# Embedding lookup, two-layer field-interaction network and MLP for 2048 samples

A Trainium2 kernel in raw Bass, and a series of changes to it. Each change is traced through the code, then its result is given.

The kernel works through 16 tiles of 128 samples, each cut into four chunks of 32, with one instruction stream per engine and explicit semaphores. GpSimd gathers most embedding rows, while a one-hot matmul looks up eleven fields; TensorE transposes the rows, which ScalarE copies into `eT`, and SP copies shifted field ranges into `bases`. For each chunk VectorE multiplies pairs of bases into `products`, ScalarE rounds them into `product_hi`, VectorE forms the remainder `product_lo`, and TensorE contracts both with split weights into `x1_ps` in four groups. The result is transposed, combined with `e_diag` into `G`, and contracted with `w1T` into `z2`; a three-layer MLP then yields `y`, which SP stores. Counting semaphores such as `product_ready`, `hi_ready`, `lo_ready` and `contracted` advance by one per group and guard both the filling and the reuse of each buffer.

## The inputs

The reference program's inputs, by name, type and shape:

~~~text
dense_ctx: float32 [2048, 16]
ids: int32 [2048, 39]
tbl_0: float32 [1000, 16]
tbl_1: float32 [1000, 16]
tbl_2: float32 [125000, 16]
tbl_3: float32 [12500, 16]
tbl_4: float32 [12500, 16]
tbl_5: float32 [1000, 16]
tbl_6: float32 [125000, 16]
tbl_7: float32 [12500, 16]
tbl_8: float32 [125000, 16]
tbl_9: float32 [12500, 16]
tbl_10: float32 [1000, 16]
tbl_11: float32 [1250, 16]
tbl_12: float32 [125000, 16]
tbl_13: float32 [125000, 16]
tbl_14: float32 [1000, 16]
tbl_15: float32 [12500, 16]
tbl_16: float32 [125000, 16]
tbl_17: float32 [1000, 16]
tbl_18: float32 [1250, 16]
tbl_19: float32 [1250, 16]
tbl_20: float32 [125000, 16]
tbl_21: float32 [125000, 16]
tbl_22: float32 [12500, 16]
tbl_23: float32 [12500, 16]
tbl_24: float32 [1000, 16]
tbl_25: float32 [1000, 16]
tbl_26: float32 [125000, 16]
tbl_27: float32 [1250, 16]
tbl_28: float32 [125000, 16]
tbl_29: float32 [125000, 16]
tbl_30: float32 [12500, 16]
tbl_31: float32 [12500, 16]
tbl_32: float32 [1000, 16]
tbl_33: float32 [125000, 16]
tbl_34: float32 [1000, 16]
tbl_35: float32 [125000, 16]
tbl_36: float32 [12500, 16]
tbl_37: float32 [1000, 16]
tbl_38: float32 [12500, 16]
W_top1: float32 [272, 512]
b_top1: float32 [512]
W_top2: float32 [512, 256]
b_top2: float32 [256]
W_top3: float32 [256, 1]
L0_rec_W0: float32 [128, 1521]
L0_rec_W1: float32 [128, 4992]
~~~

## The kernel

This version passes the check below.

~~~python
import numpy as np
import concourse.bass as bass
from concourse import mybir
from contextlib import ExitStack
F = 39
D = 16
B = 2048
H = 128
KT = (F + 1) // 2
ROWS = F
CYCLE = F
FO = F + 1
TB = 128
TILES = B // TB
CB = 32
COLS = CB * D
CPT = TB // CB
CHUNKS = B // CB
HALF = 2 * COLS
HALVES = CHUNKS // 2
Q = COLS // 128
QB = CB // Q
ET = 4
DPB = D // ET
H1, H2 = 512, 256
M1, M2 = H1 // 128, H2 // 128
GAP = 32
E_SLOTS = 2
RG = 4
KR = 128 // RG
RB = QB // RG
HB = TB // 2
VOCAB, VK = 1000, 8
VP = VOCAB // VK
SETS = (((0, 5, 10), (1,)), ((14, 24, 34),), ((17, 25), (32, 37)))
LOOKED = tuple(f for parts in SETS for part in parts for f in part)
GATHERED = tuple(f for f in range(F) if f not in LOOKED)
NS = len(LOOKED)
SET_FIRST = tuple(sum(len(p) for q in SETS[:n] for p in q) for n in range(len(SETS) + 1))
SET_MAX = max(SET_FIRST[n + 1] - SET_FIRST[n] for n in range(len(SETS)))
STARTS = ((0, 0, 0), (1, 2, 3), (6, 12, 7), (31, 23, 22))
MIXED = (0, 13)
BASES = STARTS + (MIXED,)
PAIRS = ((0, 1), (0, 2), (0, 3), (0, 4), (1, 2), (1, 3), (2, 3))
NT = len(PAIRS)
R = 3 * F
LOOK_AT = (2, 3, 0)
E_AT = ((1, 1), (1, 2), (1, 3), (2, 0))
GROUPS = ((0, 1, 2, 0), (0, 3, 2, 2), (1, 2, 2, 4), (2, 3, 1, 6))
NG = len(GROUPS)
LOADS = sum(map(len, BASES))
LAYER1 = ((5, 5, 3, 3), (0, 0, 0, 2), (1, 3, 1, 1), (4, 4, 3, 4))
def after(engine, semaphore, value):
    if value > 0:
        engine.wait_ge(semaphore, value)
def tile_rows(k):
    return len(BASES[PAIRS[k][1]]) * F
def layer1_step(c, p):
    order = [(n, m) for n in (1, 2, 3, 0) for m in range(4)]
    first = 0
    for n, m in order:
        if (n, m) == (c, p):
            return range(first, first + LAYER1[c][p])
        first += LAYER1[n][m]
def weight_runs():
    for k, (a, b) in enumerate(PAIRS):
        for n in range(len(BASES[b])):
            shift = (BASES[b][n] - BASES[a][n]) % F
            start = BASES[a][n]
            if shift >= KT:
                shift, start = F - shift, BASES[b][n]
            yield n * F, k, start, shift, F - start
            if start:
                yield n * F + F - start, k, 0, shift, start
def cin_tower(nc, dense_t, ids, tables, w_top1, b_top1, w_top2, b_top2, w_top3, w0, w1,
              select, identity, e_scratch, out):
    f32, f32r, i32, bf16 = mybir.dt.float32, mybir.dt.float32r, mybir.dt.int32, mybir.dt.bfloat16
    ALU = mybir.AluOpType
    ACT = mybir.ActivationFunctionType
    rows_scratch = e_scratch.rearrange("b d x -> (b d x)")[0:B * D * FO].rearrange("(b d f) -> b d f", d=D, f=FO)
    runs = list(weight_runs())
    ctx = ExitStack()
    with ctx:
        def sb(name, shape, dt=f32):
            return ctx.enter_context(nc.sbuf_tensor(name, shape, dt))
        def ps(name, shape, dt=f32):
            return ctx.enter_context(nc.psum_tensor(name, shape, dt))
        def sem(name):
            return ctx.enter_context(nc.semaphore(name))
        ident = sb("ident", [128, 128])
        w0_hi = sb("w0_hi", [R, NT, H], f32r)
        w0_lo = sb("w0_lo", [R, NT, H], f32r)
        w1T = sb("w1T", [H, F, H])
        wt1_cin = sb("wt1_cin", [128, 2, H1])
        wt1_dense = sb("wt1_dense", [3 * GAP, H1], f32r)
        wt2 = sb("wt2", [128, M1, H2])
        wt3 = sb("wt3", [128, M2])
        bias1 = sb("bias1", [128, M1])
        bias2 = sb("bias2", [128, M2])
        dense_now = sb("dense_now", [3 * GAP, TB])
        dense_parts = sb("dense_parts", [3 * GAP, TB], f32r)
        row_number = sb("row_number", [128, 1])
        k_number = sb("k_number", [128, VK])
        numbers_i = sb("numbers_i", [128, 1 + VK], i32)
        id_row = sb("id_row", [128, TILES, NS])
        id_turned = sb("id_turned", [128, 2, TB], bf16)
        id_spread = sb("id_spread", [VP, NS, TB], bf16)
        id_k = sb("id_k", [128, NS, TILES])
        tab = sb("tab", [VP, NS, VK * D])
        one_hot = [sb(f"one_hot{n}", [VP, SET_MAX, TB]) for n in range(2)]
        k_mask = sb("k_mask", [128, NS, VK])
        masked = sb("masked", [128, SET_MAX, VK, D])
        ids_sb = sb("ids_sb", [128, TILES, F], i32)
        e_rows = [sb(f"e_rows{n}", [128, F * D]) for n in range(E_SLOTS)]
        e_d = sb("e_d", [128, D, 2 * F + 1])
        eT = sb("eT", [2 * F, TB, D])
        bases = [sb(f"bases{n}", [R, len(BASES), HALF]) for n in range(2)]
        products = sb("products", [R, NT, COLS])
        product_hi = sb("product_hi", [R, NT, COLS], f32r)
        product_lo = sb("product_lo", [R, NT, COLS], f32r)
        x1 = sb("x1", [H, COLS])
        x1T = sb("x1T", [128, Q, H])
        e_diag = [sb(f"e_diag{n}", [128, RB, Q, FO]) for n in range(2)]
        G = sb("G", [H, FO, 2 * TB])
        z2 = sb("z2", [H, TB])
        h1 = sb("h1", [128, M1, TB])
        h2 = sb("h2", [128, M2, TB])
        y = sb("y", [1, TB])
        id_scratch = nc.dram_tensor("id_scratch", (TILES, NS, TB), bf16, kind="Internal").ap()
        staging = G[:, :, :].rearrange("p f b -> p (f b)")
        w0_both = staging[0:R, 0:2 * NT * H].rearrange("p (a k h) -> p a k h", a=2, k=NT)
        w0_sum = w0_both[:, 0, :, :]
        wt1_dense_f = staging[0:3 * GAP, 2 * NT * H:2 * NT * H + H1]
        id_part = staging[:, 2 * NT * H + H1:2 * NT * H + H1 + 2 * NS * TILES].bitcast(i32).rearrange("p (a t s) -> p a t s", a=2, s=NS)
        x1_ps = ps("x1_ps", [H, COLS])
        x1T_ps = ps("x1T_ps", [128, COLS])
        aux_ps = ps("aux_ps", [128, COLS])
        g_ps = [ps(f"g_ps{n}", [128, Q, RB, FO]) for n in range(RG)]
        z2_ps = ps("z2_ps", [128, TB])
        mlp_ps = x1T_ps[:, :].rearrange("p (m b) -> p m b", b=TB)
        ident_loaded = sem("ident_loaded")
        ids_loaded = [sem(f"ids_loaded{n}") for n in range(2)]
        zeroed = sem("zeroed")
        w0_loaded = sem("w0_loaded")
        w0_step = sem("w0_step")
        w0_split = sem("w0_split")
        w1_loaded = sem("w1_loaded")
        wt1_dense_loaded = sem("wt1_dense_loaded")
        wt1_dense_split = sem("wt1_dense_split")
        tab_loaded = sem("tab_loaded")
        numbers_made = sem("numbers_made")
        id_parts_made = sem("id_parts_made")
        lookup_ready = sem("lookup_ready")
        id_turned_in_ps = sem("id_turned_in_ps")
        id_turned_ready = sem("id_turned_ready")
        id_stored = sem("id_stored")
        id_spread_ready = sem("id_spread_ready")
        one_hot_ready = sem("one_hot_ready")
        k_mask_ready = sem("k_mask_ready")
        looked_in_ps = sem("looked_in_ps")
        masked_ready = sem("masked_ready")
        looked_up = sem("looked_up")
        dense_loaded = sem("dense_loaded")
        dense_hi_ready = sem("dense_hi_ready")
        dense_split = sem("dense_split")
        mlp_loaded = sem("mlp_loaded")
        gathered = [sem(f"gathered{n}") for n in range(E_SLOTS)]
        e_d_ready = sem("e_d_ready")
        e_stored = sem("e_stored")
        eT_in_ps = sem("eT_in_ps")
        eT_ready = sem("eT_ready")
        bases_ready = [sem(f"bases_ready{n}") for n in range(2)]
        product_ready = sem("product_ready")
        hi_ready = sem("hi_ready")
        lo_ready = sem("lo_ready")
        contracted = sem("contracted")
        x1_ready = sem("x1_ready")
        x1T_in_ps = sem("x1T_in_ps")
        x1T_ready = sem("x1T_ready")
        e_diag_ready = [sem(f"e_diag_ready{n}") for n in range(2)]
        e_diag_zeroed = sem("e_diag_zeroed")
        g_in_ps = sem("g_in_ps")
        g_ready = sem("g_ready")
        z2_in_ps = sem("z2_in_ps")
        z2_ready = sem("z2_ready")
        h1_in_ps = sem("h1_in_ps")
        h1_ready = sem("h1_ready")
        h2_in_ps = sem("h2_in_ps")
        h2_ready = sem("h2_ready")
        y_in_ps = sem("y_in_ps")
        y_ready = sem("y_ready")
        y_stored = sem("y_stored")
        block = ctx.enter_context(nc.Block())
        @block.sync
        def _(sp):
            def store_e(t):
                sp.wait_ge(e_d_ready, t + 1)
                sp.dma_start(rows_scratch[t * TB:(t + 1) * TB, :, :], e_d[:, :, F:2 * F + 1]).then_inc(e_stored, 16)
            def load_bases(u):
                sp.wait_ge(eT_ready, u // 2 * ET + (u % 2 + 1) * (ET // 2))
                after(sp, product_ready, (u - 1) * 2 * NG)
                half = eT[:, :, :].rearrange("r b d -> r (b d)")[:, u % 2 * HALF:(u % 2 + 1) * HALF]
                for a, starts in enumerate(BASES):
                    for n, start in enumerate(starts):
                        sp.dma_start(bases[u % 2][n * F:(n + 1) * F, a, :],
                                     half[start:start + F, :]).then_inc(bases_ready[u % 2], 16)
            def spread(g):
                sp.wait_ge(e_stored, (g // CPT + 1) * 16)
                sp.wait_ge(e_diag_zeroed, 2)
                after(sp, g_in_ps, RG * (g - 1))
                rows = rows_scratch[g * CB:(g + 1) * CB, :, :].rearrange("(r q n) d f -> r n d q f", r=RG, n=RB)
                for r in range(RG):
                    for n in range(RB):
                        sp.dma_start(e_diag[g % 2][r * KR + n * D:r * KR + (n + 1) * D, n, :, :],
                                     rows[r, n]).then_inc(e_diag_ready[g % 2], 16)
            def spread_ids(t):
                sp.wait_ge(id_stored, 32)
                after(sp, one_hot_ready, t * len(SETS))
                sp.dma_start(id_spread[:, :, :], id_scratch[t:t + 1, :, :].to_broadcast([VP, NS, TB])).then_inc(id_spread_ready, 16)
            def load_dense(t):
                after(sp, dense_split, t)
                for n in range(3 * GAP // D):
                    sp.dma_start(dense_now[n * D:(n + 1) * D, :], dense_t[:, t * TB:(t + 1) * TB]).then_inc(dense_loaded, 16)
            def store_y(t):
                sp.wait_ge(y_ready, t + 1)
                sp.dma_start(out.rearrange("b o -> o b")[:, t * TB:(t + 1) * TB], y[:, :]).then_inc(y_stored, 16)
            tile_ids = ids.rearrange("(t b) f -> b t f", b=TB)
            sp.dma_start(ids_sb[:, 0:1, :], tile_ids[:, 0:1, :]).then_inc(ids_loaded[0], 16)
            sp.dma_start(ids_sb[:, 1:TILES, :], tile_ids[:, 1:TILES, :]).then_inc(ids_loaded[1], 16)
            sp.dma_start(ident[:, :], identity).then_inc(ident_loaded, 16)
            for n, f in enumerate(LOOKED):
                sp.dma_start(tab[:, n, :], tables[f].rearrange("(p k) d -> p (k d)", k=VK)).then_inc(tab_loaded, 16)
            sp.wait_ge(zeroed, 1)
            for n in range(3):
                sp.dma_start(wt1_dense_f[n * GAP:n * GAP + D, :], w_top1[2 * H:2 * H + D, :]).then_inc(wt1_dense_loaded, 16)
            sp.dma_start(w1T[:, :, :], w1).then_inc(w1_loaded, 16)
            sp.dma_start(wt1_cin[:, :, :], w_top1[0:2 * H, :].rearrange("(k p) n -> p k n", p=128)).then_inc(mlp_loaded, 16)
            sp.dma_start(wt2[:, :, :], w_top2.rearrange("(k p) n -> p k n", p=128)).then_inc(mlp_loaded, 16)
            sp.dma_start(wt3[:, :], w_top3).then_inc(mlp_loaded, 16)
            sp.dma_start(bias1[:, :], b_top1).then_inc(mlp_loaded, 16)
            sp.dma_start(bias2[:, :], b_top2).then_inc(mlp_loaded, 16)
            sp.wait_ge(id_turned_ready, 2)
            rows_of_ids = id_scratch.rearrange("t s b -> (t s) b")
            sp.dma_start(rows_of_ids[0:128, :], id_turned[:, 0, :]).then_inc(id_stored, 16)
            sp.dma_start(rows_of_ids[128:TILES * NS, :], id_turned[0:TILES * NS - 128, 1, :]).then_inc(id_stored, 16)
            spread_ids(0)
            spread_ids(1)
            store_e(0)
            sp.wait_ge(zeroed, 3)
            load_bases(0)
            for g in range(CHUNKS):
                t, c = divmod(g, CPT)
                if g % 2 == 0 and g // 2 + 1 < HALVES:
                    load_bases(g // 2 + 1)
                spread(g)
                if c == 1 and t + 1 < TILES:
                    store_e(t + 1)
                if c == 0 and t >= 3:
                    store_y(t - 3)
                if c == 1 and t >= 1:
                    load_dense(t - 1)
                if c == 1 and t + 2 < TILES:
                    spread_ids(t + 2)
            store_y(TILES - 3)
            load_dense(TILES - 1)
            store_y(TILES - 2)
            store_y(TILES - 1)
            sp.wait_ge(y_stored, 16 * TILES)
        @block.gpsimd
        def _(pool):
            nc.gpsimd.iota(numbers_i[:, 0:1], pattern=[[0, 1]], base=0, channel_multiplier=1).then_inc(numbers_made, 1)
            nc.gpsimd.iota(numbers_i[:, 1:1 + VK], pattern=[[1, VK]], base=0, channel_multiplier=0).then_inc(numbers_made, 1)
            for t in range(TILES):
                if t <= 1:
                    pool.wait_ge(ids_loaded[t], 16)
                after(pool, e_d_ready, t - E_SLOTS + 1)
                for f in GATHERED:
                    nc.gpsimd.indirect_dma_start(
                        out=e_rows[t % E_SLOTS][:, f * D:(f + 1) * D], out_offset=None, in_=tables[f],
                        in_offset=bass.IndirectOffsetOnAxis(ap=ids_sb[:, t, f:f + 1], axis=0),
                    ).then_inc(gathered[t % E_SLOTS], 16)
        @block.tensor
        def _(pe):
            def look_up(t, n):
                pe.wait_ge(one_hot_ready, t * len(SETS) + n + 1)
                after(pe, masked_ready, t * len(SETS) + n)
                if n == 0:
                    after(pe, eT_ready, t * ET)
                for m, s in enumerate(range(SET_FIRST[n], SET_FIRST[n + 1])):
                    last = nc.tensor.matmul(aux_ps[:, m * TB:(m + 1) * TB], one_hot[(t * len(SETS) + n) % 2][:, m, :], tab[:, s, :], start=True, stop=True)
                last.then_inc(looked_in_ps, 1)
            def transpose_e(t, n):
                pe.wait_ge(e_d_ready, t + 1)
                after(pe, eT_ready, t * ET + n)
                half, first = n // 2 * HB, n % 2 * (D // 2)
                for m in range(D // 2):
                    last = nc.tensor.transpose(aux_ps[0:2 * F, m * HB:(m + 1) * HB], e_d[half:half + HB, first + m, 0:2 * F],
                                               ident[half:half + HB, half:half + HB])
                last.then_inc(eT_in_ps, 1)
            def contract(g, n):
                if n == 0:
                    after(pe, x1_ready, g)
                _, _, count, first = GROUPS[n]
                pe.wait_ge(hi_ready, g * NG + n + 1)
                for k in range(first, first + count):
                    r = tile_rows(k)
                    nc.tensor.matmul(x1_ps[:, :], w0_hi[0:r, k, :], product_hi[0:r, k, :], start=(k == 0), stop=False)
                    nc.tensor.matmul(x1_ps[:, :], w0_lo[0:r, k, :], product_hi[0:r, k, :], start=False, stop=False)
                pe.wait_ge(lo_ready, g * NG + n + 1)
                for k in range(first, first + count):
                    r = tile_rows(k)
                    last = nc.tensor.matmul(x1_ps[:, :], w0_hi[0:r, k, :], product_lo[0:r, k, :],
                                            start=False, stop=(k == NT - 1))
                last.then_inc(contracted, 1)
            def transpose_x1(g):
                pe.wait_ge(x1_ready, g + 1)
                after(pe, x1T_ready, g)
                t, c = divmod(g + 1, CPT)
                if c == 2:
                    after(pe, h1_ready, M1 * (t - 1))
                if c == 3:
                    after(pe, h2_ready, M2 * (t - 1))
                if c == 0:
                    after(pe, y_ready, t - 2)
                for q in range(Q):
                    last = nc.tensor.transpose(x1T_ps[:, q * 128:(q + 1) * 128], x1[:, q * 128:(q + 1) * 128], ident[:, :])
                last.then_inc(x1T_in_ps, 1)
            def make_g(g):
                pe.wait_ge(x1T_ready, g + 1)
                pe.wait_ge(e_diag_ready[g % 2], (g // 2 + 1) * 16 * QB)
                after(pe, g_ready, RG * g)
                for q in range(Q):
                    for r in range(RG):
                        last = nc.tensor.matmul(g_ps[r][:, q, :, :], x1T[r * KR:(r + 1) * KR, q, :],
                                                e_diag[g % 2][r * KR:(r + 1) * KR, :, q, :], start=True, stop=True)
                        if q == Q - 1:
                            last.then_inc(g_in_ps, 1)
            def layer1(t, fields):
                for j in fields:
                    if j == 0:
                        pe.wait_ge(g_ready, RG * CPT * (t + 1))
                        after(pe, z2_ready, t)
                    last = nc.tensor.matmul(z2_ps[:, :], w1T[:, j, :], G[:, j, t % 2 * TB:(t % 2 + 1) * TB],
                                            start=(j == 0), stop=(j == F - 1))
                    if j == F - 1:
                        last.then_inc(z2_in_ps, 1)
            def mlp1(t, m):
                if m == 0:
                    pe.wait_ge(z2_ready, t + 1)
                    pe.wait_ge(dense_split, t + 1)
                    after(pe, x1T_ready, min(CHUNKS, (t + 2) * CPT + 1))
                cols = slice(m * 128, (m + 1) * 128)
                nc.tensor.matmul(mlp_ps[:, m, :], wt1_cin[:, 0, cols], G[:, F, t % 2 * TB:(t % 2 + 1) * TB], start=True, stop=False)
                nc.tensor.matmul(mlp_ps[:, m, :], wt1_dense[:, cols], dense_parts[:, :], start=False, stop=False)
                nc.tensor.matmul(mlp_ps[:, m, :], wt1_cin[:, 1, cols], z2[:, :], start=False, stop=True).then_inc(h1_in_ps, 1)
            def mlp2(t, p):
                if p == 0:
                    pe.wait_ge(h1_ready, (t + 1) * M1)
                    after(pe, x1T_ready, min(CHUNKS, (t + 2) * CPT + 2))
                m = p // 2
                for k in (p % 2 * 2, p % 2 * 2 + 1):
                    last = nc.tensor.matmul(mlp_ps[:, m, :], wt2[:, k, m * 128:(m + 1) * 128], h1[:, k, :],
                                            start=(k == 0), stop=(k == M1 - 1))
                if p == 3:
                    last.then_inc(h2_in_ps, 1)
            def mlp3(t):
                pe.wait_ge(h2_ready, (t + 1) * M2)
                after(pe, x1T_ready, min(CHUNKS, (t + 2) * CPT + 3))
                for k in range(M2):
                    last = nc.tensor.matmul(mlp_ps[0:1, 2, :], wt3[:, k:k + 1], h2[:, k, :], start=(k == 0), stop=(k == M2 - 1))
                last.then_inc(y_in_ps, 1)
            def filler(g, p):
                t, c = divmod(g, CPT)
                done = t - 1 if c else t - 2
                if 0 <= done < TILES:
                    layer1(done, layer1_step(c, p))
                if 0 <= t - 2 < TILES:
                    if c == 1 and p >= 2:
                        for m in range(2 * (p - 2), 2 * (p - 1)):
                            mlp1(t - 2, m)
                    if c == 2 and p >= 2:
                        mlp2(t - 2, 2 * (p - 2))
                        mlp2(t - 2, 2 * (p - 2) + 1)
                    if c == 3 and p == 3:
                        mlp3(t - 2)
                if (c, p) in E_AT and t + 1 < TILES:
                    transpose_e(t + 1, E_AT.index((c, p)))
                if p == 2 and c in LOOK_AT:
                    n = LOOK_AT.index(c)
                    ahead = t + 2 if c else t + 1
                    if ahead < TILES and not (ahead == 1 and n < 2):
                        look_up(ahead, n)
            pe.wait_ge(ident_loaded, 16)
            pe.wait_ge(lookup_ready, 1)
            nc.tensor.transpose(aux_ps[:, 0:TB], id_row[:, :, :].rearrange("b t s -> b (t s)")[:, 0:128], ident[:, :])
            nc.tensor.transpose(aux_ps[0:TILES * NS - 128, TB:2 * TB], id_row[:, :, :].rearrange("b t s -> b (t s)")[:, 128:TILES * NS],
                                ident[:, :]).then_inc(id_turned_in_ps, 1)
            pe.wait_ge(id_turned_ready, 2)
            pe.wait_ge(tab_loaded, 16 * NS)
            for n in range(len(SETS)):
                look_up(0, n)
            for n in range(ET):
                transpose_e(0, n)
            for n in range(2):
                look_up(1, n)
            pe.wait_ge(w0_split, 2)
            for g in range(CHUNKS + 2 * CPT):
                if g < CHUNKS:
                    contract(g, 0)
                filler(g, 0)
                if 0 <= g - 1 < CHUNKS:
                    transpose_x1(g - 1)
                if g < CHUNKS:
                    contract(g, 1)
                filler(g, 1)
                if g < CHUNKS:
                    contract(g, 2)
                if g == CPT + 1:
                    pe.wait_ge(w1_loaded, 16)
                if g == 2 * CPT + 1:
                    pe.wait_ge(mlp_loaded, 5 * 16)
                    pe.wait_ge(wt1_dense_split, 2)
                filler(g, 2)
                if g < CHUNKS:
                    contract(g, 3)
                if 0 <= g - 1 < CHUNKS:
                    make_g(g - 1)
                filler(g, 3)
        @block.scalar
        def _(act):
            def copy_eT(t, n):
                act.wait_ge(eT_in_ps, t * ET + n + 1)
                if n % 2 == 0:
                    after(act, bases_ready[n // 2], t * 16 * LOADS)
                half, first = n // 2 * HB, n % 2 * (D // 2)
                nc.scalar.copy(eT[:, half:half + HB, first:first + D // 2],
                               aux_ps[0:2 * F, :].rearrange("r (d b) -> r b d", b=HB)).then_inc(eT_ready, 1)
            def round_products(g, n):
                _, _, count, first = GROUPS[n]
                act.wait_ge(product_ready, g * NG + n + 1)
                after(act, contracted, (g - 1) * NG + n + 1)
                nc.scalar.copy(product_hi[:, first:first + count, :], products[:, first:first + count, :]).then_inc(hi_ready, 1)
            def copy_x1(g):
                act.wait_ge(contracted, (g + 1) * NG)
                after(act, x1T_in_ps, g)
                nc.scalar.copy(x1[:, :].rearrange("h (q r x) -> h r q x", q=Q, r=RG),
                               x1_ps[:, :].rearrange("h (r q x) -> h r q x", q=Q, r=RG)).then_inc(x1_ready, 1)
            def copy_x1T(g):
                act.wait_ge(x1T_in_ps, g + 1)
                after(act, g_in_ps, RG * g)
                nc.scalar.copy(x1T[:, :, :].rearrange("p q i -> p (q i)"), x1T_ps[:, :]).then_inc(x1T_ready, 1)
            def copy_g(g, r):
                t, c = divmod(g, CPT)
                act.wait_ge(g_in_ps, RG * (g + 1))
                if c == 0 and r == 0:
                    after(act, h1_in_ps, M1 * (t - 1))
                first = t % 2 * TB + c * CB + r * QB
                nc.scalar.copy(G[:, :, first:first + QB], g_ps[r][:, :, :, :].rearrange("i q n f -> i f (q n)")).then_inc(g_ready, 1)
            def copy_z2(t):
                act.wait_ge(z2_in_ps, t + 1)
                after(act, h1_in_ps, M1 * t)
                nc.scalar.copy(z2[:, :], z2_ps[:, :]).then_inc(z2_ready, 1)
            def relu1(t, m):
                act.wait_ge(h1_in_ps, (t + 1) * M1)
                after(act, h2_in_ps, t)
                nc.scalar.activation(h1[:, m, :], mlp_ps[:, m, :], ACT.Relu, bias=bias1[:, m:m + 1]).then_inc(h1_ready, 1)
            def relu2(t):
                act.wait_ge(h2_in_ps, t + 1)
                after(act, y_in_ps, t)
                for m in range(M2):
                    nc.scalar.activation(h2[:, m, :], mlp_ps[:, m, :], ACT.Relu, bias=bias2[:, m:m + 1]).then_inc(h2_ready, 1)
            def copy_y(t):
                act.wait_ge(y_in_ps, t + 1)
                after(act, y_stored, 16 * t)
                nc.scalar.copy(y[:, :], mlp_ps[0:1, 2, :]).then_inc(y_ready, 1)
            act.wait_ge(zeroed, 1)
            for row, k, j, shift, count in runs:
                halves = 1 if shift == 0 else 2
                act.dma_start(w0_both[row:row + count, 0:halves, k, :],
                              w0[j:j + count, 0:halves, shift, :]).then_inc(w0_loaded, 16)
            for n in range(ET):
                copy_eT(0, n)
            round_products(0, 0)
            act.wait_ge(mlp_loaded, 5 * 16)
            act.wait_ge(w0_split, 2)
            act.wait_ge(wt1_dense_split, 2)
            round_products(0, 1)
            for g in range(CHUNKS + 2 * CPT):
                t, c = divmod(g, CPT)
                tower = 0 <= t - 2 < TILES
                if 0 <= g - 1 < CHUNKS:
                    copy_x1(g - 1)
                if tower and c == 2:
                    for m in range(M1):
                        relu1(t - 2, m)
                if tower and c == 3:
                    relu2(t - 2)
                if c == 0 and 0 <= t - 3 < TILES:
                    copy_y(t - 3)
                if tower and c == 1:
                    copy_z2(t - 2)
                if g < CHUNKS:
                    round_products(g, 2)
                if 0 <= g - 2 < CHUNKS:
                    copy_g(g - 2, 0)
                    copy_g(g - 2, 1)
                if g < CHUNKS:
                    round_products(g, 3)
                if 0 <= g - 1 < CHUNKS:
                    copy_x1T(g - 1)
                if 0 <= g - 2 < CHUNKS:
                    copy_g(g - 2, 2)
                if c == 1 and t + 1 < TILES:
                    copy_eT(t + 1, 0)
                if c == 2 and t + 1 < TILES:
                    copy_eT(t + 1, 3)
                if g + 1 < CHUNKS:
                    round_products(g + 1, 0)
                if 0 <= g - 2 < CHUNKS:
                    copy_g(g - 2, 3)
                if c == 1 and t + 1 < TILES:
                    copy_eT(t + 1, 1)
                if g + 1 < CHUNKS:
                    round_products(g + 1, 1)
                if c == 1 and t + 1 < TILES:
                    copy_eT(t + 1, 2)
            copy_y(TILES - 1)
        @block.vector
        def _(dve):
            def copy_e(t):
                dve.wait_ge(gathered[t % E_SLOTS], (t // E_SLOTS + 1) * 16 * len(GATHERED))
                dve.wait_ge(looked_up, (t + 1) * sum(map(len, SETS)))
                after(dve, eT_in_ps, ET * t)
                after(dve, e_stored, 16 * t)
                rows = e_rows[t % E_SLOTS][:, :].rearrange("b (n f d) -> b d n f", n=1, d=D)
                nc.vector.tensor_copy(e_d[:, :, 0:2 * F].rearrange("b d (n f) -> b d n f", f=F),
                                      rows.to_broadcast([TB, D, 2, F])).then_inc(e_d_ready, 1)
            def make_one_hot(t, n):
                if n == 0:
                    dve.wait_ge(id_spread_ready, (t + 1) * 16)
                m = t * len(SETS) + n
                after(dve, looked_in_ps, m - 1)
                nc.vector.tensor_scalar(one_hot[m % 2][:, 0:SET_FIRST[n + 1] - SET_FIRST[n], :], id_spread[:, SET_FIRST[n]:SET_FIRST[n + 1], :],
                                        row_number[0:VP, 0:1], None, ALU.is_equal).then_inc(one_hot_ready, 1)
            def make_k_mask(t):
                after(dve, masked_ready, t * len(SETS))
                nc.vector.tensor_tensor(k_mask[:, :, :], id_k[:, :, t:t + 1].to_broadcast([128, NS, VK]),
                                        k_number[:, :].rearrange("p (s k) -> p s k", s=1).to_broadcast([128, NS, VK]),
                                        ALU.is_equal).then_inc(k_mask_ready, 1)
            def pick_rows(t, n):
                dve.wait_ge(looked_in_ps, t * len(SETS) + n + 1)
                dve.wait_ge(k_mask_ready, t + 1)
                after(dve, looked_up, t * sum(map(len, SETS)) + sum(map(len, SETS[:n])))
                first, end = SET_FIRST[n], SET_FIRST[n + 1]
                nc.vector.tensor_tensor(masked[:, 0:end - first, :, :],
                                        aux_ps[:, 0:(end - first) * TB].rearrange("b (s k d) -> b s k d", k=VK, d=D),
                                        k_mask[:, first:end, :].rearrange("b s (k d) -> b s k d", d=1).to_broadcast([128, end - first, VK, D]),
                                        ALU.mult).then_inc(masked_ready, 1)
                dve.wait_ge(masked_ready, t * len(SETS) + n + 1)
                after(dve, e_d_ready, t - E_SLOTS + 1)
                fields = e_rows[t % E_SLOTS][:, :].rearrange("b (f d) -> b f d", d=D)
                m = 0
                for part in SETS[n]:
                    step = part[1] - part[0] if len(part) > 1 else 1
                    nc.vector.tensor_reduce(fields[:, part[0]:part[-1] + 1:step, :],
                                            masked[:, m:m + len(part), :, :].rearrange("b s k d -> b s d k"),
                                            mybir.AxisListType.X, ALU.add).then_inc(looked_up, 1)
                    m += len(part)
            def split_dense(t):
                dve.wait_ge(dense_loaded, (t + 1) * 16 * 3 * GAP // D)
                after(dve, h1_in_ps, M1 * t)
                nc.vector.tensor_copy(dense_parts[:, :], dense_now[:, :]).then_inc(dense_hi_ready, 1)
                dve.wait_ge(dense_hi_ready, t + 1)
                nc.vector.tensor_tensor(dense_parts[GAP:2 * GAP, :], dense_now[GAP:2 * GAP, :],
                                        dense_parts[GAP:2 * GAP, :].bitcast(f32), ALU.subtract).then_inc(dense_split, 1)
            def multiply(g, n):
                a, b, count, first = GROUPS[n]
                u = g // 2
                cols = slice(g % 2 * COLS, (g % 2 + 1) * COLS)
                dve.wait_ge(bases_ready[u % 2], (u // 2 + 1) * 16 * LOADS)
                after(dve, lo_ready, (g - 1) * NG + n + 1)
                nc.vector.tensor_tensor(products[:, first:first + count, :], bases[u % 2][:, b:b + count, cols],
                                        bases[u % 2][:, a:a + 1, cols].to_broadcast([R, count, COLS]),
                                        ALU.mult).then_inc(product_ready, 1)
            def lower_parts(g, n):
                _, _, count, first = GROUPS[n]
                dve.wait_ge(hi_ready, g * NG + n + 1)
                after(dve, contracted, (g - 1) * NG + n + 1)
                nc.vector.tensor_tensor(product_lo[:, first:first + count, :], products[:, first:first + count, :],
                                        product_hi[:, first:first + count, :].bitcast(f32), ALU.subtract).then_inc(lo_ready, 1)
            nc.vector.memset(staging[0:R, 0:2 * NT * H + H1], 0.0).then_inc(zeroed, 1)
            for n in range(2):
                nc.vector.memset(bases[n][:, len(BASES) - 1, :], 0.0).then_inc(zeroed, 1)
            for n in range(2):
                nc.vector.memset(e_diag[n][:, :, :, :], 0.0).then_inc(e_diag_zeroed, 1)
            nc.vector.memset(e_d[:, :, 2 * F], 1.0)
            dve.wait_ge(numbers_made, 2)
            nc.vector.tensor_copy(row_number[:, :], numbers_i[:, 0:1])
            nc.vector.tensor_copy(k_number[:, :], numbers_i[:, 1:1 + VK])
            for n in range(2):
                dve.wait_ge(ids_loaded[n], 16)
            for n, f in enumerate(LOOKED):
                nc.vector.tensor_single_scalar(id_part[:, 0, :, n], ids_sb[:, :, f], 3, ALU.logical_shift_right)
                last = nc.vector.tensor_single_scalar(id_part[:, 1, :, n], ids_sb[:, :, f], VK - 1, ALU.bitwise_and)
            last.then_inc(id_parts_made, 1)
            dve.wait_ge(id_parts_made, 1)
            nc.vector.tensor_copy(id_row[:, :, :], id_part[:, 0, :, :]).then_inc(lookup_ready, 1)
            nc.vector.tensor_copy(id_k[:, :, :].rearrange("b s t -> b t s"), id_part[:, 1, :, :]).then_inc(lookup_ready, 1)
            dve.wait_ge(id_turned_in_ps, 1)
            nc.vector.tensor_copy(id_turned[:, 0, :], aux_ps[:, 0:TB]).then_inc(id_turned_ready, 1)
            nc.vector.tensor_copy(id_turned[0:TILES * NS - 128, 1, :], aux_ps[0:TILES * NS - 128, TB:2 * TB]).then_inc(id_turned_ready, 1)
            dve.wait_ge(lookup_ready, 2)
            make_k_mask(0)
            for n in range(len(SETS)):
                make_one_hot(0, n)
                pick_rows(0, n)
            dve.wait_ge(w0_loaded, 16 * len(runs))
            nc.vector.tensor_tensor(w0_sum, w0_sum, w0_both[:, 1, :, :], ALU.add).then_inc(w0_step, 1)
            dve.wait_ge(w0_step, 1)
            nc.vector.tensor_copy(w0_hi[:, :, :], w0_sum).then_inc(w0_split, 1)
            dve.wait_ge(w0_split, 1)
            nc.vector.tensor_tensor(w0_lo[:, :, :], w0_sum, w0_hi[:, :, :].bitcast(f32), ALU.subtract).then_inc(w0_split, 1)
            dve.wait_ge(wt1_dense_loaded, 48)
            nc.vector.tensor_copy(wt1_dense[:, :], wt1_dense_f).then_inc(wt1_dense_split, 1)
            dve.wait_ge(wt1_dense_split, 1)
            nc.vector.tensor_tensor(wt1_dense[2 * GAP:3 * GAP, :], wt1_dense_f[2 * GAP:3 * GAP, :],
                                    wt1_dense[2 * GAP:3 * GAP, :].bitcast(f32), ALU.subtract).then_inc(wt1_dense_split, 1)
            copy_e(0)
            make_k_mask(1)
            for n in range(2):
                make_one_hot(1, n)
                pick_rows(1, n)
            multiply(0, 0)
            for g in range(CHUNKS):
                t, c = divmod(g, CPT)
                set_at = LOOK_AT.index(c) if c in LOOK_AT else None
                ahead = t + 2 if c else t + 1
                looks = set_at is not None and ahead < TILES and not (ahead == 1 and set_at < 2)
                multiply(g, 1)
                lower_parts(g, 0)
                if looks:
                    make_one_hot(ahead, set_at)
                multiply(g, 2)
                lower_parts(g, 1)
                if c == 3 and t + 2 < TILES:
                    pick_rows(t + 2, 0)
                if c == 0 and 1 <= t and t + 1 < TILES:
                    pick_rows(t + 1, 1)
                if c == 0 and t >= 2:
                    split_dense(t - 2)
                if c == 1 and t + 1 < TILES:
                    pick_rows(t + 1, 2)
                    copy_e(t + 1)
                multiply(g, 3)
                lower_parts(g, 2)
                if c == 2 and t + 2 < TILES:
                    make_k_mask(t + 2)
                if g + 1 < CHUNKS:
                    multiply(g + 1, 0)
                lower_parts(g, 3)
            split_dense(TILES - 2)
            split_dense(TILES - 1)
_INS = ["dense_ctx", "ids"] + [f"tbl_{f}" for f in range(F)] + [
    "W_top1", "b_top1", "W_top2", "b_top2", "W_top3", "L0_rec_W0", "L0_rec_W1"]
def _constants():
    copies = np.zeros((2, FO, CYCLE), np.float32)
    copies[:, np.arange(CYCLE) % F, np.arange(CYCLE)] = 1.0
    return {"select": copies.reshape(2 * FO, -1), "identity": np.eye(128, dtype=np.float32)}
def kernel(**inputs):
    import concourse.bacc as _bacc
    from concourse.bass_utils import run_bass_kernel_spmd as _run
    nc = _bacc.Bacc("TRN2", target_bir_lowering=False, num_devices=1)
    arrays, aps = {}, {}
    given = {name: np.ascontiguousarray(inputs[name]) for name in _INS}
    given.update(_constants())
    w0 = given["L0_rec_W0"].reshape(H, F, F)
    tile, row = np.divmod(np.arange(KT * ROWS), ROWS)
    block, field = np.divmod(row, F)
    j, k = (field - block * KT) % F, (field + tile) % F
    both = np.stack([w0[:, j, k], w0[:, k, j]])
    given["L0_rec_W0"] = np.ascontiguousarray(both.reshape(2, H, KT, ROWS).transpose(3, 0, 2, 1))
    given["L0_rec_W1"] = np.ascontiguousarray(given["L0_rec_W1"].reshape(H, H, F).transpose(1, 2, 0))
    given["dense_ctx"] = np.ascontiguousarray(given["dense_ctx"].T)
    for name in ("b_top1", "b_top2", "W_top3"):
        given[name] = np.ascontiguousarray(given[name].reshape(-1, 128).T)
    for name, a in given.items():
        arrays[f"in_{name}_dram"] = a
        aps[name] = nc.dram_tensor(f"in_{name}_dram", a.shape, mybir.dt.from_np(a.dtype), kind="ExternalInput").ap()
    out = nc.dram_tensor("out_0_dram", (B, 1), mybir.dt.float32, kind="ExternalOutput").ap()
    e_scratch = nc.dram_tensor("e_scratch", (B, D, 2 * FO), mybir.dt.float32, kind="Internal").ap()
    cin_tower(nc, aps["dense_ctx"], aps["ids"], [aps[f"tbl_{f}"] for f in range(F)], aps["W_top1"], aps["b_top1"],
              aps["W_top2"], aps["b_top2"], aps["W_top3"], aps["L0_rec_W0"], aps["L0_rec_W1"],
              aps["select"], aps["identity"], e_scratch, out)
    r = _run(nc, [arrays], core_ids=[0])
    return r.results[0]["out_0_dram"]
~~~

## The check

Each version is built for the chip and then run in the instruction-level simulator with its race detector on. The run must end, and the outputs must be finite and agree with the reference within bounds. A version can fail by a data race (a PSUM bank conflict among them), a semaphore race, a deadlock, NaN or inf, wrong values, a read of memory that it has not written, or a refusal by the build. The simulator fills memory that was never written with NaN and refuses most reads of bytes that still belong to an earlier tile.

## Change 1, to the kernel above

~~~diff
--- before.py
+++ after.py
@@ -48,6 +48,7 @@
 E_AT = ((1, 1), (1, 2), (1, 3), (2, 0))
 GROUPS = ((0, 1, 2, 0), (0, 3, 2, 2), (1, 2, 2, 4), (2, 3, 1, 6))
 NG = len(GROUPS)
+NATIVE = 3
 LOADS = sum(map(len, BASES))
 LAYER1 = ((5, 5, 3, 3), (0, 0, 0, 2), (1, 3, 1, 1), (4, 4, 3, 4))
 def after(engine, semaphore, value):
@@ -55,6 +56,9 @@
         engine.wait_ge(semaphore, value)
 def tile_rows(k):
     return len(BASES[PAIRS[k][1]]) * F
+def in_parts(n):
+    _, _, count, first = GROUPS[n]
+    return range(first, first + count - (first + count - 1 == NATIVE))
 def layer1_step(c, p):
     order = [(n, m) for n in (1, 2, 3, 0) for m in range(4)]
     first = 0
@@ -90,6 +94,7 @@
         ident = sb("ident", [128, 128])
         w0_hi = sb("w0_hi", [R, NT, H], f32r)
         w0_lo = sb("w0_lo", [R, NT, H], f32r)
+        w0_native = sb("w0_native", [R, H])
         w1T = sb("w1T", [H, F, H])
         wt1_cin = sb("wt1_cin", [128, 2, H1])
         wt1_dense = sb("wt1_dense", [3 * GAP, H1], f32r)
@@ -125,7 +130,7 @@
         z2 = sb("z2", [H, TB])
         h1 = sb("h1", [128, M1, TB])
         h2 = sb("h2", [128, M2, TB])
-        y = sb("y", [1, TB])
+        y = id_turned[0:1, :, :].rearrange("p n b -> p (n b)").bitcast(f32)
         id_scratch = nc.dram_tensor("id_scratch", (TILES, NS, TB), bf16, kind="Internal").ap()
         staging = G[:, :, :].rearrange("p f b -> p (f b)")
         w0_both = staging[0:R, 0:2 * NT * H].rearrange("p (a k h) -> p a k h", a=2, k=NT)
@@ -223,7 +228,7 @@
                     sp.dma_start(dense_now[n * D:(n + 1) * D, :], dense_t[:, t * TB:(t + 1) * TB]).then_inc(dense_loaded, 16)
             def store_y(t):
                 sp.wait_ge(y_ready, t + 1)
-                sp.dma_start(out.rearrange("b o -> o b")[:, t * TB:(t + 1) * TB], y[:, :]).then_inc(y_stored, 16)
+                sp.dma_start(out.rearrange("b o -> o b")[:, t * TB:(t + 1) * TB], y).then_inc(y_stored, 16)
             tile_ids = ids.rearrange("(t b) f -> b t f", b=TB)
             sp.dma_start(ids_sb[:, 0:1, :], tile_ids[:, 0:1, :]).then_inc(ids_loaded[0], 16)
             sp.dma_start(ids_sb[:, 1:TILES, :], tile_ids[:, 1:TILES, :]).then_inc(ids_loaded[1], 16)
@@ -300,17 +305,16 @@
             def contract(g, n):
                 if n == 0:
                     after(pe, x1_ready, g)
-                _, _, count, first = GROUPS[n]
                 pe.wait_ge(hi_ready, g * NG + n + 1)
-                for k in range(first, first + count):
-                    r = tile_rows(k)
-                    nc.tensor.matmul(x1_ps[:, :], w0_hi[0:r, k, :], product_hi[0:r, k, :], start=(k == 0), stop=False)
-                    nc.tensor.matmul(x1_ps[:, :], w0_lo[0:r, k, :], product_hi[0:r, k, :], start=False, stop=False)
+                if NATIVE in range(GROUPS[n][3], GROUPS[n][3] + GROUPS[n][2]):
+                    r = tile_rows(NATIVE)
+                    nc.tensor.matmul(x1_ps[:, :], w0_native[0:r, :], products[0:r, NATIVE, :], start=False, stop=False)
+                for k in in_parts(n):
+                    nc.tensor.matmul(x1_ps[:, :], w0_hi[:, k, :], product_hi[:, k, :], start=(k == 0), stop=False)
+                    nc.tensor.matmul(x1_ps[:, :], w0_lo[:, k, :], product_hi[:, k, :], start=False, stop=False)
                 pe.wait_ge(lo_ready, g * NG + n + 1)
-                for k in range(first, first + count):
-                    r = tile_rows(k)
-                    last = nc.tensor.matmul(x1_ps[:, :], w0_hi[0:r, k, :], product_lo[0:r, k, :],
-                                            start=False, stop=(k == NT - 1))
+                for k in in_parts(n):
+                    last = nc.tensor.matmul(x1_ps[:, :], w0_hi[:, k, :], product_lo[:, k, :], start=False, stop=(k == NT - 1))
                 last.then_inc(contracted, 1)
             def transpose_x1(g):
                 pe.wait_ge(x1_ready, g + 1)
@@ -436,7 +440,7 @@
                 nc.scalar.copy(eT[:, half:half + HB, first:first + D // 2],
                                aux_ps[0:2 * F, :].rearrange("r (d b) -> r b d", b=HB)).then_inc(eT_ready, 1)
             def round_products(g, n):
-                _, _, count, first = GROUPS[n]
+                first, count = in_parts(n)[0], len(in_parts(n))
                 act.wait_ge(product_ready, g * NG + n + 1)
                 after(act, contracted, (g - 1) * NG + n + 1)
                 nc.scalar.copy(product_hi[:, first:first + count, :], products[:, first:first + count, :]).then_inc(hi_ready, 1)
@@ -579,11 +583,13 @@
                 cols = slice(g % 2 * COLS, (g % 2 + 1) * COLS)
                 dve.wait_ge(bases_ready[u % 2], (u // 2 + 1) * 16 * LOADS)
                 after(dve, lo_ready, (g - 1) * NG + n + 1)
+                if NATIVE in range(first, first + count):
+                    after(dve, contracted, (g - 1) * NG + n + 1)
                 nc.vector.tensor_tensor(products[:, first:first + count, :], bases[u % 2][:, b:b + count, cols],
                                         bases[u % 2][:, a:a + 1, cols].to_broadcast([R, count, COLS]),
                                         ALU.mult).then_inc(product_ready, 1)
             def lower_parts(g, n):
-                _, _, count, first = GROUPS[n]
+                first, count = in_parts(n)[0], len(in_parts(n))
                 dve.wait_ge(hi_ready, g * NG + n + 1)
                 after(dve, contracted, (g - 1) * NG + n + 1)
                 nc.vector.tensor_tensor(product_lo[:, first:first + count, :], products[:, first:first + count, :],
@@ -617,6 +623,7 @@
             dve.wait_ge(w0_loaded, 16 * len(runs))
             nc.vector.tensor_tensor(w0_sum, w0_sum, w0_both[:, 1, :, :], ALU.add).then_inc(w0_step, 1)
             dve.wait_ge(w0_step, 1)
+            nc.vector.tensor_copy(w0_native[:, :], w0_sum[:, NATIVE, :])
             nc.vector.tensor_copy(w0_hi[:, :, :], w0_sum).then_inc(w0_split, 1)
             dve.wait_ge(w0_split, 1)
             nc.vector.tensor_tensor(w0_lo[:, :, :], w0_sum, w0_hi[:, :, :].bitcast(f32), ALU.subtract).then_inc(w0_split, 1)
~~~

Product tile `NATIVE` is now contracted as one fp32 matmul of `w0_native` with `products` instead of through its rounded parts, and `y` becomes an fp32 view of `id_turned`. Two things are to be checked: whether `multiply` overwrites that tile of `products` only after the matmul in `contract` has read it, and whether every access to `id_turned` is ordered before `copy_y` first writes `y`.

`GROUPS[1]` is `(0, 3, 2, 2)`, so tile 3 lies in group 1 and `in_parts(1)` is tile 2 alone. `contract(g, 1)` reads `products[0:78, 3, :]` first and raises `contracted` on its last matmul. The Trainium skill's page on TensorE says that matmuls complete in program order, so count `4 * g + 2` covers that read, and `multiply(g + 1, 1)` waits for exactly this count. `contract(g, 1)` needs `lower_parts(g, 1)`, which VectorE issues ahead of `multiply(g + 1, 1)`, so the new wait closes no circle.

Two vector copies write `id_turned`; SP waits for `id_turned_ready` 2 before two DMAs read it. `spread_ids(0)` waits for `id_stored` 32, both DMAs in full. Its `id_spread_ready` gates `make_one_hot(0, 0)`, whose `one_hot_ready` gates `look_up(0, 0)`. `mlp3(0)` follows on TensorE and raises `y_in_ps` to 1, for which `copy_y(0)` waits.

`w0_native` takes the 512 bytes per partition that `y` gave up, and its copy precedes both `w0_split` increments that TensorE awaits.

Verdict: it passes the check.

Result: the version passed the check.

## Change 2, on top of change 1

This one passes the check and is taken as given; a later change starts from it.

~~~diff
--- before.py
+++ after.py
@@ -476,7 +476,7 @@
             def copy_y(t):
                 act.wait_ge(y_in_ps, t + 1)
                 after(act, y_stored, 16 * t)
-                nc.scalar.copy(y[:, :], mlp_ps[0:1, 2, :]).then_inc(y_ready, 1)
+                nc.scalar.copy(y, mlp_ps[0:1, 2, :]).then_inc(y_ready, 1)
             act.wait_ge(zeroed, 1)
             for row, k, j, shift, count in runs:
                 halves = 1 if shift == 0 else 2
~~~

## Change 3, to the kernel above

~~~diff
--- before.py
+++ after.py
@@ -125,7 +125,7 @@
         z2 = sb("z2", [H, TB])
         h1 = sb("h1", [128, M1, TB])
         h2 = sb("h2", [128, M2, TB])
-        y = sb("y", [1, TB])
+        y = id_turned[0:1, :, :].rearrange("p n b -> p (n b)").bitcast(f32)
         id_scratch = nc.dram_tensor("id_scratch", (TILES, NS, TB), bf16, kind="Internal").ap()
         staging = G[:, :, :].rearrange("p f b -> p (f b)")
         w0_both = staging[0:R, 0:2 * NT * H].rearrange("p (a k h) -> p a k h", a=2, k=NT)
~~~

The separate buffer `y` is replaced by an fp32 view of partition 0 of the bf16 buffer `id_turned`. Two things are to be checked: whether that view has the shape, size and alignment that `copy_y` and `store_y` need through `y[:, :]`, and whether the vector writes and `id_stored` DMA reads of `id_turned` are ordered before the first `copy_y`.

`id_turned` is `[128, 2, TB]` in bf16, so its row 0 holds 2 × 128 × 2 = 512 bytes. The rearrangement gives 1 by 256 bf16 elements, and `.bitcast(f32)` makes them 1 by 128 fp32, the shape of `mlp_ps[0:1, 2, :]` and of the slice of `out` in `store_y`. Every buffer allocated ahead of `id_turned` has a 4-byte type, so the row starts at a multiple of 4, as the Trainium skill's page on SBUF requires of an fp32 operand. `y[:, :]` selects the whole view.

Two vector copies write `id_turned`, and SP waits for `id_turned_ready` 2 before its two DMAs read it. Each adds 16 to `id_stored`, and `spread_ids(0)` waits for 32. The DMA it then issues raises `id_spread_ready` to 16 for `make_one_hot(0, 0)`, whose `one_hot_ready` releases `look_up(0, 0)`. TensorE reaches `mlp3(0)` only after that matmul, and `copy_y(0)` waits for its `y_in_ps`. Between tiles, `copy_y(t)` still waits for `y_stored` at `16 * t`, so `copy_y` writes the shared row only after all these accesses.

Verdict: it passes the check.

Result: the version passed the check.

## Change 4, on top of change 2

~~~diff
--- before.py
+++ after.py
@@ -440,7 +440,7 @@
                 nc.scalar.copy(eT[:, half:half + HB, first:first + D // 2],
                                aux_ps[0:2 * F, :].rearrange("r (d b) -> r b d", b=HB)).then_inc(eT_ready, 1)
             def round_products(g, n):
-                first, count = in_parts(n)[0], len(in_parts(n))
+                _, _, count, first = GROUPS[n]
                 act.wait_ge(product_ready, g * NG + n + 1)
                 after(act, contracted, (g - 1) * NG + n + 1)
                 nc.scalar.copy(product_hi[:, first:first + count, :], products[:, first:first + count, :]).then_inc(hi_ready, 1)
~~~

`round_products` again rounds every tile of its group into `product_hi`, tile `NATIVE` included, while `lower_parts` and `contract` keep using `in_parts`. Two things are to be checked: whether its write of tile `NATIVE` in `product_hi` conflicts with no other access, and whether its read of that tile in `products` is ordered after the `multiply` that fills it and before the one that overwrites it.

For group 1 `round_products` now writes `product_hi[:, 2:4, :]`, inside the buffer's seven tiles. `in_parts(1)` is `range(2, 3)`, so `lower_parts(g, 1)` reads `product_hi` tile 2 only, and `contract(g, 1)` uses tile 2 for its rounded parts and takes tile 3 from `products`. Tile 3 of `product_hi` is thus written by ScalarE alone and read by no engine. `round_products(g + 1, 1)` waits for `contracted` at `4 * g + 2`, which `contract(g, 1)` raises after its wait for `hi_ready` at that count, so two writes of the tile do not overlap. `hi_ready` still rises once per group, so its counts are unchanged.

`multiply(g, 1)` fills tiles 2 and 3 on all 117 rows. In rows 78 to 116 the source `bases[n][:, 4, :]` holds the zeros of the opening `memset`, so the copy reads only written bytes. `round_products(g, 1)` waits for `product_ready` at `4 * g + 2`, the count that `multiply(g, 1)` raises. `lower_parts(g, 1)` waits for `hi_ready` at `4 * g + 2`, raised when that copy completes, and then raises `lo_ready` to `4 * g + 2`. `multiply(g + 1, 1)` waits for that `lo_ready` count, so it overwrites tile 3 only after ScalarE has read it.

Verdict: it passes the check.

Result: the version passed the check.
